# A change to a kernel

A Trainium2 kernel in raw Bass. Each change is traced through the code before it is run; then its result is given, and at the end why.

## The inputs

From the reference program:

~~~python
kernel_name = 'mk_seq_postln_d1_jaxref_r8_557d6e'
~~~

The reference program's inputs, by name, type and shape:

~~~text
L0_attn_x: float32 [8, 512, 128]
L0_attn_Wq: float32 [128, 128]
L0_attn_Wk: float32 [128, 64]
L0_attn_Wv: float32 [128, 64]
L0_attn_Wo: float32 [128, 128]
L0_attn_lambda_q1: float32 [4]
L0_attn_lambda_k1: float32 [4]
L0_attn_lambda_q2: float32 [4]
L0_attn_lambda_k2: float32 [4]
L0_attn_rms_w: float32 [8]
L0_ffn_router_w: float32 [128, 8]
L0_ffn_router_b: float32 [8]
L0_ffn_w1: float32 [8, 128, 1024]
L0_ffn_w2: float32 [8, 512, 128]
~~~

## The kernel

This version passes the check below. Parts that the changes do not touch are left out, as marked.

~~~python
import math
from contextlib import ExitStack
import numpy as np
import concourse.bass as bass
from concourse import mybir
F32 = mybir.dt.float32
BF16 = mybir.dt.bfloat16
U32 = mybir.dt.uint32
I32 = mybir.dt.int32
ALU = mybir.AluOpType
ACT = mybir.ActivationFunctionType
AX = mybir.AxisListType
B, T, E = 8, 512, 128
P = 128
H, KVH = 16, 8
HD = E // H // 2
NI = T // P
NX = 8
FFN = 512
NF = FFN // P
LAMBDA_INIT = 0.8 - 0.6 * math.exp(-0.3 * 12)
# ... lines 22 to 33 stand in the diff
CH = [0, 8, 1, 7, 2, 6, 3, 5, 4]
NC = len(CH)
NU = 2 * NC
LAG = 2
# ... lines 38 to 43 left out
SLOT = 256
NSLOT = B * T // SLOT + NX - 1
NTILE = B * T // P
# ... lines 47 to 57 left out
WIDE = [2] * FIRST[2] + [2 if i < PAIRS else 1 for i in ORDER]
# ... lines 59 to 68 left out
SORTED_ROWS = NX * REGION + PAD
RING = 4
XW = E + 2
# ... lines 72 to 83 left out
JOBS_SHORT = {"stats": (8, 9), "choose": (9, 7), "chance": (9, 12), "place": (9, 13)}
def jobs_at(g, u):
    for b in range(B - 1):
        for name, (lag, first, steps) in JOBS.items():
# ... lines 88 to 140 left out
    return nat, st, nat_at, st_at
# ... lines 142 to 148 stand in the diff
        def bank(name, width=512):
# ... lines 150 to 163 stand in the diff
        sign = sb("sign", [P, 2, P])
        wv_s = sb("wv_s", [P, KVH * 2 * HD])
# ... lines 166 to 177 left out
        xr = sb("xr", [P, 4, T])
# ... lines 179 to 195 stand in the diff
        ot = sb("ot", [P, T])
        on_s = sb("on_s", [P, NI, KVH, 2, 2 * VW])
        rl = sb("rl", [P, NI * KVH * 4])
        at = sb("at", [P, NI * KVH * 4, 2 * HD])
# ... lines 200 to 264 left out
        base_i = sb("base_i", [P, NSLOT], I32)
# ... lines 266 to 282 stand in the diff
        rstd2 = sb("rstd2", [P, 2, SLOT // P])
        shift2 = sb("shift2", [P, 2, SLOT // P])
# ... lines 285 to 288 left out
        s_bits = sem("s_bits")
# ... lines 290 to 301 stand in the diff
        s_lexp = sem("s_lexp")
        s_won = sem("s_won")
        s_first = sem("s_first")
# ... lines 305 to 316 stand in the diff
        s_msp = sem("s_msp")
        s_mw = sem("s_mw")
        s_mrow = [sem(f"s_mrow{i}") for i in range(SUPER)]
        s_st = sem("s_st")
# ... lines 321 to 332 left out
        s_zero = sem("s_zero")
        s_rt = sem("s_rt")
        s_rexp = sem("s_rexp")
        s_total = sem("s_total")
# ... lines 337 to 340 left out
        s_valid = sem("s_valid")
        s_pad = sem("s_pad")
        s_spare = sem("s_spare")
        s_padded = sem("s_padded")
        s_scat = [sem(f"s_scat{i}") for i in range(3)]
# ... lines 346 to 359 left out
        def wait(eng, s, n):
            if not isinstance(n, int) or n > 0:
                eng.wait_ge(s, n)
# ... lines 363 to 381 left out
        def batch_of(g, lag):
            b = (g - lag) // SUPER
            return b if (g - lag) % SUPER == 0 and 0 <= b < B else None
# ... lines 385 to 399 left out
        TERMS_OF = [sorted(enumerate(parts_of), key=lambda of: of[1]) for parts_of in (Q_PART, K_PART)]
        PART_DONE = [1, 3, 4]
        HALF = [slice(0, T // 2), slice(T // 2, T)]
# ... lines 403 to 499 stand in the diff
                    sp.dma_start(xt_s[:, :], xT[:, b + 1]).then_inc(s_xt, 16)
                for b in range(B - 1):
                    if g == SUPER * b + (CHAIN_SHORT if b == B - 2 else CHAIN)["wo"][0] + 1:
                        emptied(sp, "wo", b)
# ... lines 504 to 511 stand in the diff
                c = COLUMN[j]
                row = sp.value_load(es_i[0:1, c:c + 1], min_val=0, max_val=(NX - 1) * P)
                sp.dma_start(wbuf[:, j % RING, :], w12[bass.ds(row, P), :]).then_inc(s_wg[j % RING], 16)
            for j in range(RING):
                weights(j)
# ... lines 517 to 524 stand in the diff
                if j >= RING:
                    weights(j)
                if j in FIRST:
# ... lines 528 to 531 left out
                    wait(sp, s_scat[i], 16 * NI * (1 if i else GROUP_BATCH[0] + 1))
# ... lines 533 to 535 left out
                row = sp.value_load(base_i[0:1, c:c + 1], min_val=0, max_val=SORTED_ROWS - SLOT)
                sp.dma_start(xs[:, j % RING, 0:WIDE[j], :], x_sorted[bass.ds(row, P * WIDE[j]), :]
                             .rearrange("(a p) d -> p a d", p=P)).then_inc(s_xs[j % RING], 16)
# ... lines 539 to 541 left out
        def _(pe):
            def nat_bank(s, u):
# ... lines 544 to 614 stand in the diff
                wait(pe, s_sfree, ST_OUT[ST_NO["exp", s, 2 * max(of) + 1]])
                if step == 0:
                    wait(pe, s_ot, s)
                    if s % SUPER == 0 and s:
                        wait(pe, s_sfree, ST_OUT[ST_NO["v", s // SUPER]])
                for v in range(2):
                    pos = of[v]
                    kb = CH[pos] if v == 0 else NB - CH[pos]
                    for r in range(2):
                        t = 2 * v + r
                        cols = prob[:, pos, r, 0:T - L * kb] if v == 0 else prob[:, pos, r, L * kb:T]
                        m = pe.matmul(pv_b[32 * t:32 * t + 32, L * kb:T], v_aug[:, vb, kv + v, kb, :], cols,
                                      start=kb == 0, stop=True, skip_group_check=True)
# ... lines 628 to 637 stand in the diff
            def project_v(bk):
# ... lines 639 to 641 left out
            def use(name, n):
                bk, done, no, _ = place(name, n)
# ... lines 644 to 649 left out
# ... lines 650 to 656 stand in the diff
                    for i in range(NI):
                        m = pe.transpose(bk[:, i * P:(i + 1) * P], ot[:, i * P:(i + 1) * P], ident[:, :])
                elif name == "turn_attn":
                    wait(pe, s_post, 4 * n + 4)
                    for i in range(NI):
# ... lines 662 to 668 stand in the diff
# ... lines 669 to 696 left out
                m.then_inc(done, 1)
            pe.wait_ge(s_wq, 16)
            pe.wait_ge(s_sign, 2 + 16)
            pe.wait_ge(s_xr, 4)
            for a in range(2):
                project(a, banks[a], slice(0, T)).then_inc(s_first, 1)
# ... lines 703 to 710 stand in the diff
            for g in range(PHASES):
                for t in range(NC):
# ... lines 713 to 792 left out
        def _(act):
# ... lines 794 to 813 left out
            def take(name, n):
                if name in FOR_DVE:
                    return
                bk, done, no, free = place(name, n)
                wait(act, done, no + 1)
                if name == "v":
                    wait(act, s_pv, NPV * SUPER * (n - 1))
# ... lines 821 to 827 stand in the diff
                    if q == 0 and n:
                        wait(act, s_post, 4 * (n // SUPER - 1) + 1)
                    dst = on_s[:, :, 2 * q:2 * q + 2, :, :].rearrange("p i k r c -> p i (k r) c")
                    src = bk[:, :].rearrange("p (i t c) -> p i t c", i=NI, t=4)[:, :, :, 0:2 * VW]
                elif name == "turn_attn":
                    if n:
                        emptied(act, "wo", n - 1)
                    dst, src = dt_s[:, :], bk[:, :]
                elif name[0] in "qk":
                    a, cols = "qk".index(name[0]), HALF[len(name) - 1]
                    wait(act, s_split[a], 4 * n)
                    dst, src = rot[:, a, cols], bk[:, cols]
# ... lines 840 to 852 left out
            def part(a, k):
                if k == 0:
                    wait(act, s_first, a + 1)
                wait(act, s_split[a], 2 * k)
                nc.scalar.activation(parts[:, a, k, :], (banks[a][:, :], rest[:, a, :])[k], ACT.Copy)\
                    .then_inc(s_split[a], 1)
            part(0, 0)
            part(0, 1)
            part(1, 0)
            for term, of in TERMS_OF[1]:
# ... lines 863 to 874 stand in the diff
# ... lines 875 to 888 left out
            def normalise(j):
# ... lines 890 to 892 left out
                for a in range(WIDE[j]):
                    nc.scalar.activation(ynorm[:, n % 2, a, :], ymix[:, n % 2, a, :], ACT.Identity,
# ... lines 895 to 903 stand in the diff
                    nc.scalar.activation(sa[:, f, 0:P * WIDE[j]], banks[f][:, 0:P * WIDE[j]], ACT.Silu).then_inc(s_silu, 1)
            take_ot(NS - 1)
# ... lines 906 to 922 left out
# ... lines 923 to 929 stand in the diff
                pool.memset(v_aug[L * j:L * j + L, :, :, :, VW * j + 2 * HD:VW * j + VW]
                            .rearrange("p b k n v -> p (b k n) v"), 1.0).then_inc(s_vzero, 1)
            def turn(bn, i):
                wait(pool, s_xt, 16 * (bn + 1))
                if i == 0 and bn > 1:
                    wait(pool, s_st, ST_NO["k2", bn - 1] + 1)
                nc.gpsimd.tensor_tensor(xr[:, i, :], xt_s[:, :], rope[:, i, :], ALU.mult).then_inc(s_xr, 1)
            def split(bn, a, k):
                wait(pool, s_split[a], 4 * bn + k)
                if k == 0:
# ... lines 940 to 946 stand in the diff
                    m = nc.gpsimd.tensor_tensor(rest[:, a, :], rot[:, a, :], parts[:, a, 0, :], ALU.subtract)
                elif k == 2:
                    m = nc.gpsimd.tensor_copy(parts[:, a, 1, :], rest[:, a, :])
# ... lines 950 to 978 stand in the diff
# ... lines 979 to 1012 left out
            def layer_norm(b):
# ... lines 1014 to 1020 left out
                for i in range(NI):
                    nc.gpsimd.tensor_scalar(x1_all[:, NI * b + i, 0:E], res[:, i, :], bag[:, i, 0:1], rstd[:, i:i + 1],
# ... lines 1023 to 1029 stand in the diff
                    wait(pool, s_padded, 16 * NX)
                for n in range(NI * b, NI * b + NI):
                    nc.gpsimd.indirect_dma_start(out=x_sorted,
                                                 out_offset=bass.IndirectOffsetOnAxis(pos_u[:, n:n + 1], 0),
# ... lines 1034 to 1041 stand in the diff
                        split_max(g - 1)
                    for a in range(2):
# ... lines 1044 to 1055 stand in the diff
                    b = batch_of(g, 6)
                    if b is not None:
# ... lines 1058 to 1106 left out
            scatter(NSLOT - 1)
# ... lines 1108 to 1125 stand in the diff
                V.tensor_tensor(dst, src, parts[:, a, k, :], ALU.subtract).then_inc(s_split[a], 1)
# ... lines 1127 to 1131 left out
            dve.wait_ge(s_rope, 16)
# ... lines 1133 to 1151 stand in the diff
                V.tensor_tensor(lam_p[:, :, :], lam_s[:, 0:4:2, :], lam_s[:, 1:4:2, :], ALU.mult).then_inc(s_lam, 1)
                dve.wait_ge(s_lam, 1)
                V.tensor_reduce(lam_d[:, 0:2], lam_p[:, :, :], AX.X, ALU.add).then_inc(s_lam, 1)
# ... lines 1155 to 1181 left out
            def weigh(b, k):
# ... lines 1183 to 1188 left out
                else:
                    wait(dve, s_rl, 3 * b + 2)
                    second = rl[:, :].rearrange("p (n j) -> p n j", j=2)[:, :, 1]
                    V.tensor_scalar(second, second, lam_n[:, 0:1], None, ALU.mult).then_inc(s_rl, 1)
            def row_max(s, u):
                no, i = NAT_NO["max", s, u], CH[u // 2]
                if u < 2:
                    wait(dve, s_mt, 2 * (s - 1))
                wait(dve, s_nat, no + 1)
                V.tensor_reduce(mr[:, s % 2, u % 2, i, i:i + NB],
                                nat_b[no % NAT_RING][:, :].rearrange("p (n t) -> p n t", t=L), AX.X, ALU.max)\
                    .then_inc(s_nfree, 1)
# ... lines 1201 to 1208 stand in the diff
                bk, done, no, free = place(name, n)
                wait(dve, done, no + 1)
# ... lines 1211 to 1234 left out
            def choose(b, k):
# ... lines 1236 to 1249 left out
                elif k == 4:
                    V.tensor_reduce(rtop[:, :], place_f[:, :, :], AX.X, ALU.max).then_inc(s_rt, 1)
                elif k == 5:
                    V.tensor_tensor(new, place_f[:, :, :], over(rtop[:, :], BT, 2), ALU.is_equal).then_inc(s_rt, 1)
# ... lines 1254 to 1260 stand in the diff
                if k == 0:
                    wait(dve, s_rexp, b + 1)
                    V.tensor_reduce(rsum[:, :], chance[:, :, :], AX.X, ALU.add).then_inc(s_rt, 1)
                else:
                    V.reciprocal(x1_all[:, NI * b:NI * b + NI, E], rsum[:, :]).then_inc(s_rt, 1)
# ... lines 1266 to 1295 left out
            def group(i):
# ... lines 1297 to 1324 left out
                if i:
                    step(V.tensor_tensor(used[:, i, :], used[:, i, :], used[:, i - 1, :], ALU.add))
                    step(V.tensor_tensor(pad_f[:, :], io_region, total[:, i, :], ALU.add))
                    V.tensor_copy(pad_i[:, :], pad_f[:, :]).then_inc(s_pad, 1)
# ... lines 1329 to 1335 stand in the diff
                V.tensor_tensor(per2[:, 0, :], blocks[:, 0, :], used[:, 1, :], ALU.subtract)
# ... lines 1337 to 1357 left out
            def valid_rows():
# ... lines 1359 to 1364 left out
                step(V.scalar_tensor_tensor(sums2[:, 0:n], sums[:, 0:n], last[:, 0:1], base_f[:, 0:n],
# ... lines 1366 to 1372 stand in the diff
                        row_max(g, u)
# ... lines 1374 to 1421 left out
            def mix(j):
# ... lines 1423 to 1426 left out
                rows_of = xs[:, n, 0:w, E + 1].bitcast(U32)
# ... lines 1428 to 1434 stand in the diff
                                           xs[:, n, a, E:E + 1], xs[:, n, a, 0:E], ALU.mult, ALU.add)\
                        .then_inc(s_ln, 1)
                wait(dve, s_ln, m + 1 + w)
                for a in range(w):
                    V.bn_stats(bst2[:, a, :], ymix[:, par, a, :]).then_inc(s_ln, 1)
# ... lines 1440 to 1495 left out
def kernel(L0_attn_x, L0_attn_Wq, L0_attn_Wk, L0_attn_Wv, L0_attn_Wo, L0_attn_lambda_q1, L0_attn_lambda_k1,
# ... lines 1497 to 1499 left out
    import concourse.bacc as bacc
# ... lines 1501 to 1507 stand in the diff
    k_col = ((kv * 2 + j) * HD + d).ravel()
# ... lines 1509 to 1515 left out
    before = (np.arange(P)[:, None] < np.arange(P)[None, :]).astype(f)
# ... lines 1517 to 1521 left out
    two = np.concatenate([(k16 + 1) * SLOT - P + 0.5, k16 * SLOT + 0.5])
# ... lines 1523 to 1525 left out
    rows = np.arange(B * T, dtype=f).reshape(NTILE, P).T
# ... lines 1527 to 1538 stand in the diff
        "lam": np.concatenate([np.asarray(a) for a in (L0_attn_lambda_q1, L0_attn_lambda_k1, L0_attn_lambda_q2,
                                                       L0_attn_lambda_k2)]),
        "rms": np.tile(np.asarray(L0_attn_rms_w), H)[:, None],
        "router_w": np.asarray(L0_ffn_router_w), "router_b": np.asarray(L0_ffn_router_b),
# ... lines 1543 to 1551 stand in the diff
    arrays = {"in_" + k: np.ascontiguousarray(v) for k, v in arrays.items()}
# ... lines 1553 to 1559 left out
~~~

## The check

Each version is built for the chip and then run in the instruction-level simulator with its race detector on. The run must end, and the outputs must be finite and agree with the reference within bounds. A version can fail by a data race, a semaphore race, a deadlock, NaN or inf, wrong values, a read of memory that it has not written, or a refusal by the build. The simulator fills memory that was never written with NaN and refuses most reads of bytes that still belong to an earlier tile.

## Change 1, to the kernel above

~~~diff
--- before.py
+++ after.py
@@ -22,12 +22,14 @@
 RMS_EPS, LN_EPS = 1e-6, 1e-5
 MASKED = -1e30
 BIG = 3e38
+MINUS_ONES = float(np.uint32(0xBF80BF80).view(np.float32))
 Q_PART = [0, 0, 0, 1, 1, 2]
 K_PART = [0, 1, 2, 0, 1, 0]
 TERMS = len(Q_PART)
 L = 64
 NB = T // L
-MROW = 2 * TERMS * HD
+KROWS = TERMS * HD
+MAXROWS = 3
 VW = 2 * HD + 1
 SUPER = KVH // 2
 NS = B * SUPER
@@ -142,7 +144,7 @@
 NAT_NO, ST_NO, NAT_OUT, ST_OUT = rings()
 NAT_RING, ST_RING = 3, 4
 def build(nc, xT, x, wq, wv, wo, lam, rms, router_w, router_b, w12, c_rope, c_sign, c_ident, c_mask, c_tri, c_iota,
-          c_minus, c_rows, c_pad, out):
+          c_rows, c_pad, out):
     with ExitStack() as ctx:
         def sb(name, shape, dt=F32):
             return ctx.enter_context(nc.sbuf_tensor(name, shape, dt))
@@ -150,14 +152,15 @@
             return ctx.enter_context(nc.psum_tensor(name, [P, width], F32))
         def sem(name):
             return ctx.enter_context(nc.semaphore(name))
-        qk_parts = nc.dram_tensor("qk_parts", (B, 2, TERMS, 4, 2, HD // 2, KVH, T), BF16).ap()
-        qk_apart = nc.dram_tensor("qk_apart", (B, 2, TERMS, 4, 2, HD // 2, KVH, 2 * T), BF16).ap()
-        max_rows = nc.dram_tensor("max_rows", (NS, 2, 2, NB, 3, 2, L), BF16).ap()
+        qk_parts = nc.dram_tensor("qk_parts", (B, 2, 2, SUPER * 2, TERMS, HD // 2, 4, T), BF16).ap()
+        max_rows = nc.dram_tensor("max_rows", (NS, 2, 3, 2, 2, NB, L), BF16).ap()
         x_sorted = nc.dram_tensor("x_sorted", (SORTED_ROWS, XW), F32).ap()
         rope = sb("rope", [P, 4, T])
         ident = sb("ident", [P, P])
-        bits = sb("bits", [P, 4, P], BF16)
-        ident_b, ident_h, mask_h, turned_h = (bits[:, i, :] for i in range(4))
+        bits = sb("bits", [P, 6, P], BF16)
+        ident_b = bits[:, 0, :]
+        unit_h = bits[:, 1, :].rearrange("p (h m) -> p h m", h=2)
+        mask_h, turned_h = (bits[:, 2 + 2 * i:4 + 2 * i, :].rearrange("p h (n t) -> p h n t", n=2) for i in range(2))
         tri = sb("tri", [P, 2, P], BF16)
         iota = sb("iota", [P, 4 * 16 + 2 * NX + NX * NX + 5 * 16 + SLOT // P + 1 + NTILE])
         wq_s = sb("wq_s", [P, 4, P])
@@ -179,17 +182,13 @@
         rot = sb("rot", [P, 2, T])
         rest = sb("rest", [P, 2, T])
         parts = sb("parts", [P, 2, 3, T], BF16)
-        apart = sb("apart", [P, 2, 3, NB, 2, L], BF16)
         v_aug = sb("v_aug", [P, 2, KVH, NB, 32])
-        qd = sb("qd", [P, KVH, T], BF16)
-        rows = sb("rows", [P, KVH * T * 3], BF16)
-        kd = rows[:, 0:KVH * T].rearrange("p (k t) -> p k t", k=KVH)
-        qz = rows[:, KVH * T:].rearrange("p (k n j l) -> p k n j l", k=KVH, n=NB, j=2)
-        kz = sb("kz", [P, KVH, NB, 2, L], BF16)
+        qd = sb("qd", [P, 2, 2, 2, T], BF16)
+        kd = sb("kd", [P, 2, 2, 2, T], BF16)
         mr = sb("mr", [P, 2, 2, NC, 2 * NB])
         mt = sb("mt", [P, 2, 2, 2, NB])
-        mrest = sb("mrest", [P, 4 * NB])
-        msplit = sb("msplit", [P, 4 * NB, 3], BF16)
+        mrest = sb("mrest", [P, 2, 2 * NB])
+        msplit = sb("msplit", [P, 2, 3, 2 * NB], BF16)
         mturn = sb("mturn", [96, P], BF16)
         work = sb("work", [P, NU * T])
         prob = work[:, :].rearrange("p (i r t) -> p i r t", i=NC, r=2)
@@ -266,17 +265,14 @@
         pad_f = sb("pad_f", [P, NX])
         pad_i = sb("pad_i", [P, NX], I32)
         row_u = sb("row_u", [P, NSLOT, SLOT // P], U32)
-        XS, SA = RING * SLOT // P * XW, NF * SLOT
-        wbuf = rows[:, :].bitcast(F32).rearrange("p (n h) -> p n h", n=RING)
+        XS = RING * SLOT // P * XW
+        wbuf = sb("wbuf", [P, RING, 3 * FFN])
         xr_flat = xr[:, :, :].rearrange("p i t -> p (i t)")
         xs = xr_flat[:, 0:XS].rearrange("p (n a d) -> p n a d", n=RING, a=SLOT // P)
         xst = xr_flat[:, XS:XS + 2 * SLOT].rearrange("p (n t) -> p n t", n=2)
-        gaps = apart[:, :, :, :, :, :].rearrange("p a k n j l -> p (a k n j l)").bitcast(F32)
-        sa = gaps[:, 0:SA].rearrange("p (f t) -> p f t", f=NF)
-        u_s = gaps[:, SA:3 * SA].rearrange("p (n f t) -> p n f t", n=2, f=NF)
-        keys = kz[:, :, :, :, :].rearrange("p k n j l -> p (k n j l)").bitcast(F32)
-        ymix, ynorm = (keys[:, 2 * SLOT * i:2 * SLOT * i + 2 * SLOT].rearrange("p (n a d) -> p n a d", n=2, d=E)
-                       for i in range(2))
+        sa = sb("sa", [P, NF, SLOT])
+        u_s = sb("u_s", [P, 2, NF, SLOT])
+        ymix, ynorm = (sb(name, [P, 2, SLOT // P, E]) for name in ("ymix", "ynorm"))
         bst2 = sb("bst2", [P, SLOT // P, 6])
         bag2 = sb("bag2", [P, 2, SLOT // P, 2])
         var2 = sb("var2", [P, 2, SLOT // P])
@@ -290,12 +286,10 @@
         s_sign = sem("s_sign")
         s_rope = sem("s_rope")
         s_const = sem("s_const")
-        s_minus = sem("s_minus")
-        s_rclear, s_kclear = sem("s_rclear"), sem("s_kclear")
+        s_kminus = sem("s_kminus")
         s_xt = sem("s_xt")
         s_xn = sem("s_xn")
         s_half = sem("s_half")
-        s_azero = sem("s_azero")
         s_mzero = sem("s_mzero")
         s_vzero = sem("s_vzero")
         s_lam = sem("s_lam")
@@ -305,12 +299,9 @@
         s_xr = sem("s_xr")
         s_split = [sem("s_split_q"), sem("s_split_k")]
         s_written = [sem("s_written_q"), sem("s_written_k")]
-        s_apart = [sem("s_apart_q"), sem("s_apart_k")]
-        s_stored = [sem("s_stored_q"), sem("s_stored_k")]
-        s_gapped = sem("s_gapped")
         s_vaug = sem("s_vaug")
-        s_qz = [sem(f"s_qz{i}") for i in range(SUPER)]
-        s_kz = [sem(f"s_kz{i}") for i in range(SUPER)]
+        s_qd = [sem(f"s_qd{i}") for i in range(SUPER)]
+        s_kd = [sem(f"s_kd{i}") for i in range(SUPER)]
         s_nat = sem("s_nat")
         s_nfree = sem("s_nfree")
         s_mt = sem("s_mt")
@@ -403,97 +394,58 @@
         def write_parts(eng, bn, a):
             for term, part in TERMS_OF[a]:
                 wait(eng, s_split[a], 4 * bn + PART_DONE[part])
-                eng.dma_start(qk_parts[bn, a, term].rearrange("g r d k t -> (g r d k) t"),
+                eng.dma_start(qk_parts[bn, a, :, :, term].rearrange("f x d w t -> (f x) (d w) t"),
                               parts[:, a, part, :]).then_inc(s_written[a], 16)
-        def write_apart(eng, bn, a):
-            for term, part in TERMS_OF[a]:
-                wait(eng, s_apart[a], 2 * part + 2 if bn == 0 else 2 * bn + 6)
-                eng.dma_start(qk_apart[bn, a, term].rearrange("g r d k t -> (g r d k) t"),
-                              apart[:, a, part, :, :, :].rearrange("p n j l -> p (n j l)"))\
-                    .then_inc(s_gapped if bn and a == 0 else s_stored[a], 16)
-        def stored(eng, a, bn):
-            if bn and a == 0:
-                eng.wait_ge(s_gapped, STORED * bn)
-            else:
-                eng.wait_ge(s_stored[a], STORED * (bn + 1))
-        def load_dense(eng, dst, bn, a, q, done):
+        def group_of(s, r):
+            return L * (s % SUPER // 2) + L // 2 * r
+        def load_rows(eng, dst, s, a, done):
             for r in range(2):
-                eng.dma_start(dst[L * r:L * r + MROW, 2 * q:2 * q + 2, :].rearrange("p k t -> p (k t)"),
-                              qk_parts[bn, a, :, :, r, :, 2 * q:2 * q + 2, :]
-                              .rearrange("m g d k t -> (m g) d (k t)")).then_inc(done, 16)
-        def load_apart(eng, dst, bn, a, q, r, done):
-            eng.dma_start(dst[L * r:L * r + MROW, 2 * q:2 * q + 2, :, :, :].rearrange("p k n j l -> p (k n j l)"),
-                          qk_apart[bn, a, :, :, r, :, 2 * q:2 * q + 2, :]
-                          .rearrange("m g d k t -> (m g) d (k t)")).then_inc(done, 16)
+                lo = group_of(s, r)
+                eng.dma_start(dst[lo:lo + KROWS, s % 2].rearrange("p v j t -> p (v j t)"),
+                              qk_parts[s // SUPER, a, :, 2 * (s % SUPER) + r].rearrange("f m d w t -> (m d) f (w t)"))\
+                    .then_inc(done, 16)
         STORED = 16 * TERMS
-        LOADED = 16 * 4
+        LOADED = 16 * 2
+        MAXED = 16 * 2
         @block.sync
         def _(sp):
             def max_out(s):
                 wait(sp, s_sfree, ST_OUT[ST_NO["turn_max", s]])
-                sp.dma_start(max_rows[s].rearrange("v r q k j l -> (v r q k) (j l)"), mturn[:, :]).then_inc(s_mw, 16)
+                for j in range(2):
+                    sp.dma_start(max_rows[s, :, :, :, j].rearrange("r k v q l -> (r k v) q l"),
+                                 mturn[:, L * j:L * j + L]).then_inc(s_mw, 16)
             def max_in(s):
-                q = s % SUPER
-                wait(sp, s_mw, 16 * (s + 1))
+                wait(sp, s_mw, 32 * (s + 1))
                 for r in range(2):
-                    for v in range(2):
-                        sp.dma_start(qd[L * r + MROW:L * r + MROW + 6, 2 * q + v, :]
-                                     .rearrange("p (q l) -> p q l", l=L),
-                                     max_rows[s, v, r].rearrange("q k j l -> (k j) q l")).then_inc(s_mrow[q], 16)
+                    lo = group_of(s, r) + KROWS
+                    sp.dma_start(qd[lo:lo + MAXROWS, s % 2].rearrange("p v j t -> p (v j t)"),
+                                 max_rows[s, r].rearrange("k v j q l -> k (v j q l)")).then_inc(s_mrow[s % SUPER], 16)
             sp.dma_start(xt_s[:, :], xT[:, 0]).then_inc(s_xt, 16)
-            def row_operands(s, dst):
-                b, q = s // SUPER, s % SUPER
-                if s >= SUPER:
-                    wait(sp, s_nat, NAT_NO["max", s - SUPER, NU - 1] + 1)
-                if dst is qz:
-                    stored(sp, 0, b)
-                    for r in range(2):
-                        load_apart(sp, qz, b, 0, q, r, s_qz[q])
-                else:
-                    wait(sp, s_written[1], STORED * (b + 1))
-                    load_dense(sp, kd, b, 1, q, s_qz[q])
-            def key_operands(s):
+            def operands(s):
                 b, q = s // SUPER, s % SUPER
                 if s >= SUPER:
                     wait(sp, s_st, ST_NO["exp", s - SUPER, NU - 1] + 1)
-                wait(sp, s_written[0], STORED * (b + 1))
-                stored(sp, 1, b)
-                load_dense(sp, qd, b, 0, q, s_kz[q])
-                for r in range(2):
-                    load_apart(sp, kz, b, 1, q, r, s_kz[q])
-            wait(sp, s_xr, 4)
+                for a, dst, done in ((1, kd, s_kd), (0, qd, s_qd)):
+                    wait(sp, s_written[a], STORED * (b + 1))
+                    load_rows(sp, dst, s, a, done[q])
+            sp.wait_ge(s_xr, 4)
             sp.dma_start(bits[:, :, :], c_mask).then_inc(s_bits, 16)
-            write_apart(sp, 0, 0)
-            wait(sp, s_first, 3)
+            write_parts(sp, 0, 0)
+            sp.wait_ge(s_first, 3)
             sp.dma_start(xt_s[:, :], xT[:, 1]).then_inc(s_xt, 16)
-            sp.wait_ge(s_rclear, 2)
-            row_operands(0, qz)
-            row_operands(0, kd)
+            sp.wait_ge(s_kminus, 1)
+            operands(0)
             for g in range(PHASES):
                 if g == 2:
                     sp.dma_start(x_sorted[NX * REGION:SORTED_ROWS, :], c_pad).then_inc(s_spare, 16)
+                if g + 1 < NS:
+                    operands(g + 1)
                 if 0 <= g - 1 < NS:
                     max_out(g - 1)
-                if g + 1 < NS:
-                    row_operands(g + 1, qz)
-                if 0 <= g - 1 < NS:
                     max_in(g - 1)
-                if g + 1 < NS:
-                    row_operands(g + 1, kd)
-                if g == 0:
-                    write_parts(sp, 0, 0)
-                    write_apart(sp, 0, 1)
-                    sp.wait_ge(s_kclear, 2)
-                    for r in range(2):
-                        sp.dma_start(kz[L * r + MROW:L * r + MROW + 6, :, :, :, :].rearrange("p k n j l -> p (k n j l)"),
-                                     c_minus).then_inc(s_minus, 16)
-                if g < NS:
-                    key_operands(g)
                 for a in range(2):
                     if batch_of(g, a - 3):
                         write_parts(sp, batch_of(g, a - 3), a)
-                if batch_of(g, -1):
-                    write_apart(sp, batch_of(g, -1), 1)
                 b = batch_of(g, -2)
                 if b and b + 1 < B:
                     wait(sp, s_sfree, ST_OUT[ST_NO["v", b]])
@@ -504,8 +456,6 @@
                         sp.dma_start(xn[:, :, :], x[(b + 1) * T:(b + 2) * T, :].rearrange("(i p) d -> p i d", p=P))\
                             .then_inc(s_xn, 16)
             def weights(j):
-                if j == 0:
-                    wait(sp, s_nat, NAT_NO["max", NS - 1, NU - 1] + 1)
                 if j in FIRST:
                     sp.wait_ge(s_es, FIRST.index(j) + 1)
                 wait(sp, s_y, j - RING + 1)
@@ -517,8 +467,8 @@
             wait(sp, s_st, ST_NO["k2", B - 1] + 1)
             for j in range(NSLOT):
                 if j == RING:
-                    wait(sp, s_pad, 1)
-                    wait(sp, s_spare, 16)
+                    sp.wait_ge(s_pad, 1)
+                    sp.wait_ge(s_spare, 16)
                     for e in range(NX):
                         row = sp.value_load(pad_i[0:1, e:e + 1], min_val=0, max_val=SORTED_ROWS - PAD)
                         sp.dma_start(x_sorted[bass.ds(row, PAD), :], c_pad).then_inc(s_padded, 16)
@@ -544,71 +494,67 @@
                 return nat_b[NAT_NO["max", s, u] % NAT_RING]
             def st_bank(s, u):
                 return st_b[ST_NO["exp", s, u] % ST_RING]
+            def mask(bk, lo, h, wide, table, first, step, cols, start):
+                for c in range(2):
+                    pe.matmul(bk[L * c:L * c + L, :].rearrange("p (n t) -> p n t", t=L)[:, first:first + step * (wide - 1) + 1:step, cols],
+                              unit_h[lo:lo + L // 2, h, :], table[lo:lo + L // 2, h, 0:wide, cols],
+                              start=start, stop=True, skip_group_check=not start)
             def nat_mask(s, u):
-                i, r = CH[u // 2], u % 2
-                bk, lo = nat_bank(s, u), L * r
-                if 0 < i < NB:
-                    pe.matmul(bk[:, :].rearrange("p (n t) -> p n t", t=L)[:, NB - 1 - i:NB:i, :],
-                              ident_h[lo:lo + L, :], mask_h[lo:lo + L, :], start=True, stop=True)
-                else:
-                    pe.matmul(bk[:, T - L:T], ident_h[lo:lo + L, :], mask_h[lo:lo + L, 0:L], start=True, stop=True)
-            def nat_a(s, u):
-                i, r = CH[u // 2], u % 2
-                bk, lo, kv, wa = nat_bank(s, u), L * r, 2 * (s % SUPER), L * (NB - i)
-                m = pe.matmul(bk[:, 0:wa], qz[lo:lo + L, kv, NB - 1 - i].rearrange("p j l -> p (j l)"),
-                              kd[lo:lo + L, kv, 0:wa], start=False, stop=True, skip_group_check=True)
-                if i == 0:
-                    m.then_inc(s_nat, 1)
-            def nat_b_(s, u):
-                i, r = CH[u // 2], u % 2
-                bk, lo, kv, wa = nat_bank(s, u), L * r, 2 * (s % SUPER) + 1, L * (NB - i)
-                pe.matmul(bk[:, wa:T], qz[lo:lo + L, kv, i - 1].rearrange("p j l -> p (j l)"),
-                          kd[lo:lo + L, kv, 0:T - wa], start=False, stop=True, skip_group_check=True)\
-                    .then_inc(s_nat, 1)
+                i = CH[u // 2]
+                bk, lo = nat_bank(s, u), group_of(s, u % 2)
+                first, step, wide = (NB - 1 - i, i, 2) if 0 < i < NB else (NB - 1, 1, 1)
+                mask(bk, lo, 0, wide, mask_h, first, step, slice(0, L), True)
+                mask(bk, lo, 1, wide, mask_h, first, step, slice(L // 2, L), False)
+            def nat_part(s, u, second):
+                i = CH[u // 2]
+                bk, lo, wa = nat_bank(s, u), group_of(s, u % 2), L * (NB - i)
+                n, cols, keys = (i - 1, slice(wa, T), T - wa) if second else (NB - 1 - i, slice(0, wa), wa)
+                for c in range(2):
+                    m = pe.matmul(bk[L * c:L * c + L, cols], qd[lo:lo + KROWS, s % 2, second, c, L * n:L * n + L],
+                                  kd[lo:lo + KROWS, s % 2, second, c, 0:keys],
+                                  start=False, stop=True, skip_group_check=True)
+                return m
             def st_mask(s, u):
-                i, r = CH[u // 2], 1 - u % 2
-                bk, lo = st_bank(s, u), L * r
-                if 0 < i < NB:
-                    pe.matmul(bk[:, :].rearrange("p (n t) -> p n t", t=L)[:, 0:NB - i + 1:NB - i, :],
-                              ident_h[lo:lo + L, :], turned_h[lo:lo + L, :], start=True, stop=True)
-                else:
-                    pe.matmul(bk[:, 0:L], ident_h[lo:lo + L, :], turned_h[lo:lo + L, 0:L], start=True, stop=True)
-            def st_a(s, u):
-                i, r = CH[u // 2], 1 - u % 2
-                bk, lo, kv, wa = st_bank(s, u), L * r, 2 * (s % SUPER), L * (NB - i)
-                m = pe.matmul(bk[:, 0:wa], kz[lo:lo + L, kv, i].rearrange("p j l -> p (j l)"), qd[lo:lo + L, kv, L * i:T],
-                              start=False, stop=True, skip_group_check=True)
-                if i == 0:
-                    m.then_inc(s_st, 1)
-            def st_b_(s, u):
-                i, r = CH[u // 2], 1 - u % 2
-                bk, lo, kv, wa = st_bank(s, u), L * r, 2 * (s % SUPER) + 1, L * (NB - i)
-                pe.matmul(bk[:, wa:T], kz[lo:lo + L, kv, NB - i].rearrange("p j l -> p (j l)"), qd[lo:lo + L, kv, wa:T],
-                          start=False, stop=True, skip_group_check=True).then_inc(s_st, 1)
+                i = CH[u // 2]
+                bk, lo = st_bank(s, u), group_of(s, 1 - u % 2)
+                step, wide = (NB - i, 2) if 0 < i < NB else (NB, 1)
+                mask(bk, lo, 1, wide, turned_h, 0, step, slice(0, L), True)
+                mask(bk, lo, 0, wide, turned_h, 0, step, slice(0, L // 2), False)
+            def st_part(s, u, second):
+                i = CH[u // 2]
+                bk, lo, wa = st_bank(s, u), group_of(s, 1 - u % 2), L * (NB - i)
+                n, cols, queries = (NB - i, slice(wa, T), slice(wa, T)) if second else (i, slice(0, wa), slice(L * i, T))
+                for c in range(2):
+                    m = pe.matmul(bk[L * c:L * c + L, cols],
+                                  kd[lo:lo + KROWS + MAXROWS, s % 2, second, c, L * n:L * n + L],
+                                  qd[lo:lo + KROWS + MAXROWS, s % 2, second, c, queries],
+                                  start=False, stop=True, skip_group_check=True)
+                return m
             def scores(g, u):
                 i = CH[u // 2]
                 has_nat, has_st = g < NS, 0 <= g - LAG < NS
                 if has_nat:
                     if u == 0:
-                        wait(pe, s_qz[g % SUPER], LOADED * (g // SUPER + 1))
+                        wait(pe, s_kd[g % SUPER], LOADED * (g // SUPER + 1))
+                        wait(pe, s_qd[g % SUPER], LOADED * (g // SUPER + 1))
                     nat_wait(pe, NAT_NO["max", g, u])
                     nat_mask(g, u)
                 if has_st:
                     s = g - LAG
                     if u == 0:
-                        wait(pe, s_kz[s % SUPER], LOADED * (s // SUPER + 1))
-                        wait(pe, s_mrow[s % SUPER], LOADED * (s // SUPER + 1))
-                        wait(pe, s_minus, 32)
+                        wait(pe, s_mrow[s % SUPER], MAXED * (s // SUPER + 1))
                     st_wait(pe, ST_NO["exp", s, u])
                     st_mask(s, u)
-                if has_nat and i < NB:
-                    nat_a(g, u)
-                if has_st and i < NB:
-                    st_a(g - LAG, u)
-                if has_nat and i:
-                    nat_b_(g, u)
-                if has_st and i:
-                    st_b_(g - LAG, u)
+                order = [0] if i == 0 else [1] if i == NB else [0, 1] if 2 * i > NB else [1, 0]
+                for second in order:
+                    if has_nat:
+                        m = nat_part(g, u, second)
+                        if second == order[-1]:
+                            m.then_inc(s_nat, 1)
+                    if has_st:
+                        m = st_part(g - LAG, u, second)
+                        if second == order[-1]:
+                            m.then_inc(s_st, 1)
             def pv(s, step):
                 kv, vb = 2 * (s % SUPER), (s // SUPER) % 2
                 of = STEPS[step]
@@ -628,10 +574,10 @@
                 m.then_inc(s_pv, 1)
             def project(a, bk, cols):
                 for c in range(4):
-                    lo, f = 32 * c, c % 2
+                    lo, f = 32 * c, c // 2
                     pe.matmul(bk[lo:lo + 32, cols], wq_s[:, 2 * a, lo:lo + 32], xr[:, 2 * f, cols], start=True, stop=False)
                 for c in range(4):
-                    lo, f = 32 * c, c % 2
+                    lo, f = 32 * c, c // 2
                     m = pe.matmul(bk[lo:lo + 32, cols], wq_s[:, 2 * a + 1, lo:lo + 32], xr[:, 2 * f + 1, cols], start=False,
                                   stop=True)
                 return m
@@ -650,7 +596,7 @@
                 if name == "turn_max":
                     wait(pe, s_msp, 4 * (n + 1))
                     m = pe.transpose(bk[0:96, 0:P // 2].bitcast(BF16),
-                                     msplit[:, :, :].rearrange("p c k -> p (c k)"), ident_b[:, :])
+                                     msplit[:, :, :, :].rearrange("p c k q -> p (c k q)"), ident_b[:, :])
                 elif name == "turn_ot":
                     wait(pe, s_const, ALL_CONST)
                     wait(pe, s_ot, n + 1)
@@ -662,7 +608,7 @@
                         m = pe.transpose(bk[:, i * P:(i + 1) * P],
                                          dn[:, 16 * i:16 * i + 16, :].rearrange("p n v -> p (n v)"), ident[:, :])
                 elif name == "wo":
-                    wait(pe, s_won, 1)
+                    pe.wait_ge(s_won, 1)
                     emptied(pe, "turn_attn", n)
                     for i in range(NI):
                         m = pe.matmul(bk[:, i * P:(i + 1) * P], dt_s[:, i * P:(i + 1) * P], wo_n[:, :],
@@ -703,8 +649,6 @@
             pe.wait_ge(s_wv, 16)
             project_v(banks[4]).then_inc(s_first, 1)
             pe.wait_ge(s_bits, 16)
-            pe.wait_ge(s_rclear, 2)
-            pe.wait_ge(s_kclear, 2)
             pe.wait_ge(s_vaug, 4)
             for a in range(2):
                 pe.wait_ge(s_split[a], 2)
@@ -821,7 +765,7 @@
                     take_v(bk, n, s_sfree)
                     return
                 if name == "turn_max":
-                    wait(act, s_mw, 16 * n)
+                    wait(act, s_mw, 32 * n)
                     dst, src = mturn[:, :], bk[0:96, 0:P // 2].bitcast(BF16)
                 elif name == "turn_ot":
                     q = n % SUPER
@@ -863,12 +807,12 @@
                 if term == 1:
                     part(1, 1)
                 wait(act, s_split[1], PART_DONE[of])
-                act.dma_start(qk_parts[0, 1, term].rearrange("g r d k t -> (g r d k) t"), parts[:, 1, of, :])\
+                act.dma_start(qk_parts[0, 1, :, :, term].rearrange("f x d w t -> (f x) (d w) t"), parts[:, 1, of, :])\
                     .then_inc(s_written[1], 16)
             act.wait_ge(s_first, 3)
             act.wait_ge(s_vzero, 3)
             take_v(banks[4], 0, s_vaug)
-            act.wait_ge(s_qz[0], LOADED)
+            act.wait_ge(s_qd[0], LOADED)
             for dst, src in consts:
                 nc.scalar.dma_start(dst, src).then_inc(s_const, 16)
             nc.scalar.dma_start(xn[:, :, :], x[0:T, :].rearrange("(i p) d -> p i d", p=P)).then_inc(s_xn, 16)
@@ -895,9 +839,6 @@
                                          bias=shift2[:, n % 2, a:a + 1],
                                          scale=rstd2[:, n % 2, a:a + 1]).then_inc(s_norm, 1)
             def silu(j):
-                if j == 0:
-                    for a in range(2):
-                        stored(act, a, B - 1)
                 for f in range(NF):
                     wait(act, s_h, NF * j + f + 1)
                     wait(act, s_u, NF * (j - 1) + f + 1)
@@ -923,7 +864,8 @@
         @block.gpsimd
         def _(pool):
             pool.memset(half[:, :], -0.5).then_inc(s_half, 1)
-            pool.memset(kd[:, :, :].rearrange("p k t -> p (k t)").bitcast(F32), 0.0).then_inc(s_rclear, 1)
+            pool.memset(kd[:, :, :, :, :].rearrange("p n v j t -> p (n v j t)").bitcast(F32), MINUS_ONES)\
+                .then_inc(s_kminus, 1)
             pool.memset(v_aug[:, :, :, :, :].rearrange("p b k n v -> p (b k n v)"), 0.0).then_inc(s_vzero, 1)
             for j in range(2):
                 pool.wait_ge(s_vzero, j + 1)
@@ -940,7 +882,6 @@
                     wait(pool, s_sfree, ST_OUT[ST_NO[("q2", "k2")[a], bn]])
                 if k != 1:
                     wait(pool, s_written[a], STORED * bn)
-                    wait(pool, s_apart[a], 2 * bn + 4)
                 if k == 0:
                     m = nc.gpsimd.tensor_copy(parts[:, a, 0, :], rot[:, a, :])
                 elif k == 1:
@@ -950,29 +891,19 @@
                 else:
                     m = nc.gpsimd.tensor_tensor(parts[:, a, 2, :], rest[:, a, :], parts[:, a, 1, :], ALU.subtract)
                 m.then_inc(s_split[a], 1)
-            def set_apart(bn, a):
-                wait(pool, s_split[a], 4 * bn + 4)
-                stored(pool, a, bn - 1)
-                wait(pool, s_scat[0], 16 * NI * (bn - 3))
-                for j in range(2):
-                    wait(pool, s_apart[a], 2 * bn + 4 + j)
-                    nc.gpsimd.tensor_copy(apart[L * j:L * j + L, a, :, :, j, :].rearrange("p k n l -> p (k n) l"),
-                                          parts[L * j:L * j + L, a, :, :].rearrange("p k (n l) -> p (k n) l", l=L))\
-                        .then_inc(s_apart[a], 1)
-                pool.wait_ge(s_apart[a], 2 * bn + 6)
             def split_max(s):
-                src = mt[:, s % 2, :, :, :].rearrange("p v r q -> p (v r q)")
+                src = mt[:, s % 2, :, :, :].rearrange("p r v q -> p r (v q)")
                 n = 4 * s
                 wait(pool, s_mt, 2 * (s + 1))
                 if s:
                     wait(pool, s_sfree, ST_OUT[ST_NO["turn_max", s - 1]])
-                nc.gpsimd.tensor_copy(msplit[:, :, 0], src).then_inc(s_msp, 1)
+                nc.gpsimd.tensor_copy(msplit[:, :, 0, :], src).then_inc(s_msp, 1)
                 wait(pool, s_msp, n + 1)
-                nc.gpsimd.tensor_tensor(mrest[:, :], src, msplit[:, :, 0], ALU.subtract).then_inc(s_msp, 1)
+                nc.gpsimd.tensor_tensor(mrest[:, :, :], src, msplit[:, :, 0, :], ALU.subtract).then_inc(s_msp, 1)
                 wait(pool, s_msp, n + 2)
-                nc.gpsimd.tensor_copy(msplit[:, :, 1], mrest[:, :]).then_inc(s_msp, 1)
+                nc.gpsimd.tensor_copy(msplit[:, :, 1, :], mrest[:, :, :]).then_inc(s_msp, 1)
                 wait(pool, s_msp, n + 3)
-                nc.gpsimd.tensor_tensor(msplit[:, :, 2], mrest[:, :], msplit[:, :, 1], ALU.subtract)\
+                nc.gpsimd.tensor_tensor(msplit[:, :, 2, :], mrest[:, :, :], msplit[:, :, 1, :], ALU.subtract)\
                     .then_inc(s_msp, 1)
             NH = NI * KVH * 2
             def over_total(b):
@@ -1023,7 +954,7 @@
                                             ALU.subtract, ALU.mult).then_inc(s_x1, 1)
             def sort(b):
                 wait(pool, s_x1, NI * (b + 1))
-                wait(pool, s_zero, 3)
+                pool.wait_ge(s_zero, 3)
                 wait(pool, s_rt, RT_STEPS * b + 10)
                 wait(pool, s_pos, b + 1)
                 if b == B - 1:
@@ -1034,8 +965,6 @@
                                                  in_=x1_all[:, n, :], in_offset=None)\
                         .then_inc(s_scat[max(0, b - GROUP_BATCH[0])], 16)
             pool.wait_ge(s_vzero, 3)
-            pool.memset(kz[:, :, :, :, :].rearrange("p k n j l -> p (k n j l)").bitcast(F32), 0.0).then_inc(s_kclear, 1)
-            pool.memset(qd[:, :, :].rearrange("p k t -> p (k t)").bitcast(F32), 0.0).then_inc(s_kclear, 1)
             for g in range(PHASES):
                 for t in range(NC):
                     if t == 0 and 0 <= g - 1 < NS:
@@ -1044,12 +973,6 @@
                         b = batch_of(g, a - 3)
                         if b and t < 4:
                             split(b, a, t)
-                        if b and t == 4 and a == 0:
-                            set_apart(b, 0)
-                            write_apart(nc.gpsimd, b, 0)
-                    b = batch_of(g, -1)
-                    if b and t == 2:
-                        set_apart(b, 1)
                     b = batch_of(g, -4)
                     if b and t < 4:
                         turn(b, t)
@@ -1108,18 +1031,10 @@
         @block.vector
         def _(dve):
             V = nc.vector
-            V.memset(apart[:, :, :, :, :, :].rearrange("p a k n j l -> p (a k n j l)").bitcast(F32), 0.0)\
-                .then_inc(s_azero, 1)
             V.memset(cnt[:, 0, :], 0.0).then_inc(s_zero, 1)
             V.memset(last[:, NX:NX + 1], 0.0).then_inc(s_zero, 1)
             V.memset(row0[:, NX:NX + 1], float(NX * REGION)).then_inc(s_mzero, 1)
             V.memset(row02[:, :, NX:NX + 1], float(NX * REGION)).then_inc(s_mzero, 1)
-            def first_apart(a, k):
-                wait(dve, s_split[a], PART_DONE[k])
-                for j in range(2):
-                    V.tensor_copy(apart[L * j:L * j + L, a, k, :, j, :],
-                                  parts[L * j:L * j + L, a, k, :].rearrange("p (n l) -> p n l", l=L))\
-                        .then_inc(s_apart[a], 1)
             def first_rest(a, k):
                 wait(dve, s_split[a], 2 * k + 1)
                 src, dst = ((banks[a][:, :], rest[:, a, :]), (rest[:, a, :], parts[:, a, 2, :]))[k]
@@ -1133,19 +1048,10 @@
             dve.wait_ge(s_xt, 16)
             for i in range(4):
                 V.tensor_tensor(xr[:, i, :], xt_s[:, :], rope[:, i, :], ALU.mult).then_inc(s_xr, 1)
-            V.memset(qz[:, :, :, :, :].rearrange("p k n j l -> p (k n j l)").bitcast(F32), 0.0).then_inc(s_rclear, 1)
             V.memset(mr[:, :, :, :, :].rearrange("p a r i n -> p (a r i n)"), -BIG).then_inc(s_mzero, 1)
-            wait(dve, s_azero, 1)
-            first_rest(0, 0)
-            first_apart(0, 0)
-            first_rest(0, 1)
-            first_apart(0, 1)
-            first_apart(0, 2)
-            first_rest(1, 0)
-            first_apart(1, 0)
-            first_rest(1, 1)
-            first_apart(1, 1)
-            first_apart(1, 2)
+            for a in range(2):
+                for k in range(2):
+                    first_rest(a, k)
             NH = NI * KVH * 2
             def head_constants():
                 dve.wait_ge(s_const, ALL_CONST)
@@ -1201,8 +1107,8 @@
             def pair_max(s):
                 wait(dve, s_nfree, NAT_OUT[NAT_NO["max", s, NU - 1]])
                 wait(dve, s_msp, 4 * (s - 2) + 2)
-                V.tensor_reduce(mt[:, s % 2, 0, :, ::-1], mr[:, s % 2, :, 0:NB, 0:NB], AX.X, ALU.max).then_inc(s_mt, 1)
-                V.tensor_reduce(mt[:, s % 2, 1, :, :], mr[:, s % 2, :, 1:NC, NB:2 * NB], AX.X, ALU.max).then_inc(s_mt, 1)
+                V.tensor_reduce(mt[:, s % 2, :, 0, ::-1], mr[:, s % 2, :, 0:NB, 0:NB], AX.X, ALU.max).then_inc(s_mt, 1)
+                V.tensor_reduce(mt[:, s % 2, :, 1, :], mr[:, s % 2, :, 1:NC, NB:2 * NB], AX.X, ALU.max).then_inc(s_mt, 1)
             def take(name, n):
                 if name not in FOR_DVE:
                     return
@@ -1254,7 +1160,7 @@
                 elif k == 6:
                     V.tensor_reduce(cnt4[:, :], new.rearrange("p i e -> p e i"), AX.X, ALU.add).then_inc(s_rt, 1)
                 else:
-                    wait(dve, s_zero, 3)
+                    dve.wait_ge(s_zero, 3)
                     V.tensor_tensor(cnt[:, b + 1, :], cnt[:, b, :], cnt4[:, :], ALU.add).then_inc(s_rt, 1)
             def chance_of(b, k):
                 wait(dve, s_rt, RT_STEPS * b + 8 + k)
@@ -1329,7 +1235,7 @@
             def last_group():
                 j0, n = FIRST[2], COUNT[2]
                 thresholds, by_expert, by_slot = [P, 2, NX, 16], [P, 2, NX, NX], [P, 2, n, NX]
-                wait(dve, s_total, 3)
+                dve.wait_ge(s_total, 3)
                 step(V.tensor_tensor(above2[:, :, :, :], total[:, 2, :].unsqueeze(1).unsqueeze(3).to_broadcast(thresholds),
                                      over(io_two, thresholds, 2), ALU.is_gt))
                 step(V.tensor_reduce(blocks[:, :, :], above2[:, :, :, :], AX.X, ALU.add))
@@ -1366,7 +1272,7 @@
                                             ALU.add, ALU.subtract))
                 V.tensor_tensor(valid[:, :, :], over(io_lane, lanes, 1), over(sums2[:, 0:n], lanes, 2), ALU.is_lt)\
                     .then_inc(s_valid, 1)
-            wait(dve, s_mzero, 3)
+            dve.wait_ge(s_mzero, 3)
             for g in range(PHASES):
                 for u in range(NU):
                     if g < NS:
@@ -1428,7 +1334,7 @@
                 if j < FIRST[2]:
                     V.tensor_copy(row_u[:, j, :], rows_of).then_inc(s_ln, 1)
                 else:
-                    wait(dve, s_valid, 1)
+                    dve.wait_ge(s_valid, 1)
                     V.copy_predicated(row_u[:, j, 0:w], valid[:, COLUMN[j] - FIRST[2], 0:w], rows_of).then_inc(s_ln, 1)
                 for a in range(w):
                     V.scalar_tensor_tensor(ymix[:, par, a, :], banks[5 + par][:, a * P:(a + 1) * P],
@@ -1501,7 +1407,8 @@
     from concourse.bass_utils import run_bass_kernel_spmd
     f = np.float32
     x = np.ascontiguousarray(L0_attn_x).reshape(B * T, E)
-    j, f2, r, d2, kv = np.meshgrid(range(2), range(2), range(2), range(HD // 2), range(KVH), indexing="ij")
+    f2, su, r, d2, v, j = np.meshgrid(range(2), range(SUPER), range(2), range(HD // 2), range(2), range(2), indexing="ij")
+    kv = 2 * su + v
     d = 2 * d2 + f2
     q_col = (((2 * kv + r) * 2 + j) * HD + d).ravel()
     q_swap = (((2 * kv + r) * 2 + j) * HD + (d ^ 2)).ravel()
@@ -1527,12 +1434,10 @@
     iota = np.concatenate([np.broadcast_to(iota, (P, iota.size)), lanes.astype(f), np.arange(P, dtype=f)[:, None],
                            rows], 1)
     spare = B * T + (np.arange(NSLOT)[None, :, None] * SLOT + lanes[:, None, :]).reshape(P, -1)
-    row = np.arange(P) % L
-    apart = (row[:, None] == row[None, :]).astype(f)
-    causal = np.where(row[None, :] > row[:, None], MASKED, 0.0)
-    minus = np.zeros((3, 2, KVH, NB, 2, L))
-    for j in range(2):
-        minus[:, j, :, :, j] = -1
+    row = np.arange(P)[:, None, None, None] % (L // 2) + L // 2 * np.arange(2)[None, :, None, None]
+    col = np.broadcast_to(np.arange(L), (P, 2, 2, L))
+    unit = (row[:, :, 0] == np.arange(L)).astype(f).reshape(P, 1, P)
+    causal, turned = (np.where(m, MASKED, 0.0).reshape(P, 2, P) for m in (col > row, row > col))
     arrays = {
         "xT": x.T.reshape(P, B, T), "x": x, "wq": np.stack([Wq[:, q_col], Wq[:, q_swap], Wk[:, k_col], Wk[:, k_swap]], 1),
         "wv": np.asarray(L0_attn_Wv), "wo": np.asarray(L0_attn_Wo),
@@ -1543,9 +1448,8 @@
         "w12": np.concatenate([np.asarray(L0_ffn_w1), w2.reshape(NX, NF, P, E).transpose(0, 2, 1, 3)
                                .reshape(NX, P, NF * E)], 2).reshape(NX * P, 3 * FFN),
         "c_rope": np.broadcast_to(rope, (P,) + rope.shape), "c_sign": np.broadcast_to(sign, (P, 2, P)).astype(f), "c_ident": np.eye(P, dtype=f),
-        "c_mask": np.concatenate([np.eye(P), apart, causal, causal.T], 1).astype(ml_dtypes.bfloat16).reshape(P, 4, P),
+        "c_mask": np.concatenate([np.eye(P)[:, None], unit, causal, turned], 1).astype(ml_dtypes.bfloat16),
         "c_tri": np.stack([before, np.ones((P, P), f)], 1).astype(ml_dtypes.bfloat16), "c_iota": iota,
-        "c_minus": minus.reshape(6, KVH * NB * 2 * L).astype(ml_dtypes.bfloat16),
         "c_rows": spare.astype(np.uint32),
         "c_pad": np.zeros((PAD, XW), f),
     }
~~~

### Trace

1. Hunks in order.
- Constants: `MINUS_ONES`, `KROWS` = 6·4 = 24, `MAXROWS` = 3.
- DRAM: `qk_parts` and `max_rows` reshaped, `qk_apart` gone.
- `bits` grows to six planes, with `unit_h`, `mask_h`, `turned_h`.
- SBUF: `apart`, `rows`, `qz`, `kz` gone; `qd`, `kd` become [P,2,2,2,T]; `wbuf`, `sa`, `u_s`, `ymix`, `ynorm` get their own bytes.
- Semaphores: the clear, apart, stored and minus ones go; `s_kminus`, `s_qd`, `s_kd` come.
- Sync: `write_parts`, `load_rows`, `operands`, `max_out`, `max_in`.
- PE: masks and products split by `c`; `project` uses `c // 2`.
- Act: `s_mw` at 32n, wait on `s_qd[0]`, stored wait gone.
- Pool: `kd` memset to minus ones, `set_apart` gone, `split_max` reshaped.
- Vector: first-batch copies gone, `mt` axes swapped.
- Host: column order and mask tables.

2. Space. Removed per partition: 12288 + 8192 + 24576 + 16384 = 61440 B. Added: qd 8192, kd 8192, wbuf 24576, sa 4096, u_s 8192, ymix and ynorm 4096, bits 512 = 57856 B. The footprint shrinks by 3584 B.

3. Host order against DRAM. Partition order is (f2, su, r, d2, v, j), with sizes 2·4·2·2·2·2 = 128. `qk_parts[bn, a, :, :, term]` has f, x=(su r), d, w=(v j), t, and the rearrange yields [16, 8, 512] in that order against `parts` [128, 512]. The shapes differ with equal counts. The old dense load already paired a [24, 2, ...] source with a 48-row destination, so the builder takes a mismatch on the source side; the new one puts the 3-D form on the destination. Element order agrees. f2 is the top bit, so 32-row chunks 0,1 have f=0 and 2,3 have f=1, which is `f = c // 2`. The sign lines are left out and cannot be read.

4. Loads. For s=5, b=1, q=1: x = 2·1+r, destination rows `group_of` = 0+32r, slot 1. The source "(m d) f (w t)" is [12, 2, 2048] into 24 rows by 2048, with rows m·4+2d+f, the same for q and k. For s=2 rows are 64 and 96, slot 0. The four s of a batch take four distinct places.

5. Are the -1 rows present and intact? 0xBF80 is bf16 -1.0, so the fp32 fill gives -1 in each half. `sp.wait_ge(s_kminus, 1)` precedes `operands(0)`, which writes only lo..lo+23. Rows lo+24..26 keep -1 for all s. In `qd` those rows come from `max_in`, and only `st_part` reads them, behind `s_mrow` ≥ 32·(s//4+1): two DMAs of 16 each. `nat_part` reads 24 rows. No unwritten byte enters a product.

6. Maxima. `mt` is [r, v, q]; `mr[:, s%2, :, 0:NB, 0:NB]` reduces to [r, i] and goes to v=0 reversed, since query is NB-1-i; v=1 has query i-1. `msplit` flattens to r·48 + k·16 + v·8 + q, 96 rows. `max_rows[s, :, :, :, j]` as "(r k v) q l": strides 6144, 2048, 1024 merge to one dim of 12, giving [12, 8, 64] against `mturn` [96, 64]. Its columns 64j..64j+63 are the query half j, matching the bank partitions `L * c`. `max_in` reads [k, (v j q l)] into three rows. Each s adds 32 to `s_mw`; `wait(act, s_mw, 32 * n)` guards the overwrite of `mturn` and SP waits 32(s+1).

7. Does the split mask cover the whole triangle? In nat, h=0 (query rows 0–31) covers all 64 columns with start; h=1 covers columns 32–63 without start. Rows 32–63 against columns 0–31 need nothing, so the triangle is complete. In st, h=1 (keys 32–63) covers 0–63 first, then h=0 columns 0–31; keys 0–31 against queries 32–63 need nothing. i=2: nat blocks 5:8:2 = 5,7, diagonals of queries 5 and 1; st blocks 0:7:6 = 0,6. i=0: block 7 in nat, block 0 in st. i=8: block 7 and block 0 again. All correct. The host tables give row = p%32 + 32h, so any 32-row group `lo` serves.

8. PSUM bits. The `start=True` for c=0 clears quadrants 0,1 of the bank, c=1 clears 2,3; the Trainium skill's PSUM page states clearing per bank and written quadrant. The second mask finds set bits and adds. The products add on mask columns and overwrite elsewhere. No start follows within a quadrant, so no partial sum is lost.

9. Row tiles. The same page warns of two row tiles writing one bank and quadrant together. All matmuls of one unit share `lo`. For g, nat uses 64·(g%4//2)+32(u%2), and st for g-2 uses the other 64 half, in another bank. Bank reuse passes through `nat_wait` and `st_wait`. K=24 or 27 from 0, 32, 64 or 96 fits one 32-row group, and the tensor-engine page allows those starts. Outputs start at 0 or 64.

10. Products. i=2 nat, v=0: n=5, columns 0:384, keys 384. v=1: n=1, columns 384:512, keys 128. St: v=0 key block 2, queries 128:512; v=1 key block 6, queries 384:512. The increment sits on the last c=1 matmul of `order[-1]`, once per unit also at i=0 and 8. Matmuls complete in program order, so it covers all of them.

11. Reuse of `qd`/`kd`. `operands(s)` waits on exp(s-4, last). That matmul comes two phases after the nat of s-4 on PE, so both readers are finished. `max_in(s)` follows `operands(s)` on SP.

12. Can SP hang PE? SP in phase g waits for exp(g-3), at the end of PE phase g-1. That needs `operands(g-1)` and `max_in(g-3)`, both issued in SP phase g-2. PE phase g needs `operands(g)` from SP phase g-1. Writes for b=1 are issued at g=1 and g=2; `operands(4)` at g=3 waits for 192. The last is `operands(31)` at g=30. No cycle appears.

13. Start-up. `s_split[0]`: Act 1, Vector 2, Act 3, Vector 4; then the same for a=1, with `part(1, 1)` at term 1. Six DMAs give 96 on each `s_written`. PE frees banks at split 2. Act waits for `s_qd[0]` after its own writes, which SP needs through `s_written`, and after `take_v`. This runs through.

14. Removed waits. The `s_apart` waits guarded `apart` and, in `split`, `parts` while it was copied into `apart`, now gone; `parts` is still guarded by `s_written` at 96·bn before k = 0, 2, 3. The weight and silu waits guarded aliases that no longer exist. `xs` keeps its k2 wait.

15. Weighing. No fault was found. The riskiest access is `st_part` reading rows lo+24..26 of both operands, closed by `s_mrow` and by `s_kminus` ahead of `operands(0)`. Residual doubt lies in the builder's view of the 3-D DRAM destinations and operands at partition 96, and in the unseen sign lines. The forecast is a pass.

Verdict before the run: it passes the check (chance of passing: 82 in 100).

### Result

The version passed the check. It also gave the right result on a Trainium2 chip.

## Why change 1 passed

A near version failed with a data race:

~~~text
RaceCondition: Serialization hazard (Pool instruction with Q7 core 0 writing SBUF partitions 64-79 then Pool instruction with Q7 core 4 writing SBUF partitions 64-79): the earlier instruction is Pool instruction #9 and engine Pool is only synchronized with Pool instructions through #8 when the current instruction issues; two Q7 cores both reading, or both writing, the same 16 SBUF partitions at the same time can corrupt data and hang the Pool engine (seen on trn2 hardware). Make the Pool engine wait for the earlier instruction's completion before it issues the current one.
Earlier instruction:
[cut]
~~~

From that version to this one:

~~~diff
--- before.py
+++ after.py
@@ -965,4 +965,5 @@
                                                  in_=x1_all[:, n, :], in_offset=None)\
                         .then_inc(s_scat[max(0, b - GROUP_BATCH[0])], 16)
+            pool.wait_ge(s_vzero, 3)
             for g in range(PHASES):
                 for t in range(NC):
~~~

The change deletes both Pool memsets (of `kz` and `qd`) that stood behind `pool.wait_ge(s_vzero, 3)`, so the wait could look obsolete. It is still needed.

The Pool stream fills `v_aug`, then writes ones on `v_aug[L * j:L * j + L, ...]`. For j=1 the operand starts at partition 64. A Pool compute operand counts its Q7 cores from its start partition, so core 0 writes 64-79. `s_vzero` goes 1, 2, 3 over these three memsets. The loop inside waits only for 1 and 2, so only the wait for 3 covers the last one.

The next printed Pool compute in the phase loop is `turn(1, 0)` at g=0. It writes `xr[:, i, :]` from partition 0, so core 4 owns 64-79. Its own wait is on `s_xt`, which says nothing about Pool. Without the restored line, core 4 can write 64-79 while core 0 is still writing there. That is the message's hazard. The pair is likely these two, since the message prints no names.

The rule that two cores must not write the same 16 partitions together comes from the message. The GPSIMD page supports half of it: consecutive Pool instructions are no barrier between the cores. In the earlier kernel the same wait preceded the `kz` memset and every later Pool instruction.

The trace in hindsight. The forecast was right. Steps 5 to 12 carried it: rows, masks, accumulation bits, maxima and buffer reuse close by printed lines, and the byte sums (61440 removed, 57856 added, 3584 less) recount correctly. There is a gap, though: steps 1 and 14 never list the deleted `kz` and `qd` memsets, and no step asks which Q7 cores write 64-79 before and after `pool.wait_ge(s_vzero, 3)`. Step 15 therefore names a different access as the riskiest. Step 3 leans on a guess about DMA shapes and leaves the sign lines unread. The pass settles for this kernel that the build takes the 3-D DMA forms and the operands at partition 96, and that the sign table suits the new column order; the chip result also was right.

To carry over. When a change deletes Pool compute instructions behind a Pool wait, find the next Pool instruction that remains. If it and an earlier one start at different partitions, check that a wait on the earlier one's completion still stands between them.
